# A change to a kernel

A Trainium2 kernel in raw Bass. Each change is traced through the code before it is run; then its result is given, and at the end why.

## The inputs

The reference program's inputs, by name, type and shape:

~~~text
x: float32 [128, 64, 256]
adj: float32 [128, 64, 64]
L0_gnn_W: float32 [256, 256]
L0_gnn_a: float32 [512, 1]
L0_ffn_Wg: float32 [256, 8]
L0_ffn_bg: float32 [8]
L0_ffn_W1: float32 [8, 256, 512]
L0_ffn_W3: float32 [8, 256, 512]
L0_ffn_W2: float32 [8, 512, 256]
~~~

## The kernel

This version passes the check below. Parts that the changes do not touch are left out, as marked.

~~~python
from contextlib import ExitStack
import concourse.bass as bass
from concourse import mybir
F32 = mybir.dt.float32
F16 = mybir.dt.float16
I32 = mybir.dt.int32
ALU = mybir.AluOpType
ACT = mybir.ActivationFunctionType
AX_X = mybir.AxisListType.X
RMAX = bass.bass_isa.ReduceOp.max
P = 128
class Chain:
    def __init__(self, eng, sem, per_round):
        self.eng, self.sem, self.per_round, self.n = eng, sem, per_round, 0
    def begin(self, rnd):
        self.base, self.n = rnd * self.per_round, 0
    def tick(self, ins):
        ins.then_inc(self.sem, 1)
        self.n += 1
    def settle(self):
        self.eng.wait_ge(self.sem, self.base + self.n)
    def link(self, ins):
        self.tick(ins)
        self.settle()
    def end(self):
        assert self.n == self.per_round, (self.n, self.per_round)
def after(eng, semaphore, value):
    if not (isinstance(value, int) and value <= 0):
        eng.wait_ge(semaphore, value)
class Group:
    def __init__(self, q, k):
        self.q, k = (q + k // 4, k % 4) if k // 4 else (q, k)
        self.number, self.pair = 4 * self.q + k, 2 * self.q + k // 2
        self.slot4, self.slot2, self.pair_slot = k, k % 2, k // 2
        self.known = isinstance(self.q, int)
    def exists(self, n):
        return not self.known or 0 <= self.number < n
def gat_moe_kernel(nc, x, adj, gat_w, gat_a, wg, bg, w1, w3, w2, out):
    NB, S, D = x.shape
    NE, _, HID = w1.shape
    T = NB * S
    KD, KH = D // P, HID // P
    G = 4
    H = 2
    NH = G // H
    NG = T // (G * P)
    NPAIR = NG // 2
    assert S == 64 and D == 256 and NE == 8 and NPAIR == NE
    TOPK = 2
# ... lines 50 to 56 stand in the diff
    assert (NT - 3) % UNROLL == 0
    WM = KD * HID
    WE = 6 * WM
    assert KH * D == WM
# ... lines 61 to 65 left out
    OOB = float(4 * T)
    x_rows = x.rearrange("b s d -> (b s) d")
    out_rows = out.rearrange("b s d -> (b s) d")
    x_v = x_rows.rearrange("(g j p) d -> g p j d", j=G, p=P)
    out_v = out_rows.rearrange("(g j p) d -> g p j d", j=G, p=P)
    adj_v = adj.rearrange("(g b) s t -> g s b t", b=2 * G)
    w1_v = w1.rearrange("e (k p) n -> e p k n", p=P)
# ... lines 73 to 80 stand in the diff
        def bank(name):
            return ctx.enter_context(nc.psum_tensor(name, [P, 512], F32))
        def sem(name):
            return ctx.enter_context(nc.semaphore(name))
        def sems(name, n=2):
            return [sem(f"{name}{i}") for i in range(n)]
# ... lines 87 to 90 left out
        lower = sb("lower", [P, P], F16)
        ones16 = sb("ones16", [P, P], F16)
# ... lines 93 to 116 left out
        xs = [sb(f"xs{i}", [P, G, D]) for i in range(4)]
# ... lines 118 to 122 left out
        nm2 = [sb(f"nm2{i}", [P, G]) for i in range(2)]
# ... lines 124 to 126 left out
        ve2, rs2 = ([b[1 - i][:, G:2 * G] for i in range(2)] for b in (ve, rs))
        nmr2 = [sb(f"nmr2{i}", [P, G]) for i in range(2)]
        xT = [sb(f"xT{i}", [P, H, KD, P]) for i in range(NH)]
        whs = [sb(f"whs{i}", [P, G, D + 2]) for i in range(2)]
# ... lines 131 to 138 left out
        exh = [sb(f"exh{i}", [P, H, D]) for i in range(NH)]
        uu = [sb(f"uu{i}", [P, H, D]) for i in range(NH)]
        x1s = [sb(f"x1s{i}", [P, G, D]) for i in range(2)]
        wgatT = x1s[0][:, 0:KD, :]
        rows = [sb(f"rows{i}", [P, 2 * G, ROW]) for i in range(2)]
# ... lines 144 to 164 left out
        ones8 = sb("ones8", [P, NE])
        cum = sb("cum", [P, NE])
        ef = sb("ef", [P, NT])
        jt = sb("jt", [P, NT])
# ... lines 169 to 171 left out
        woff = sb("woff", [P, (NT + 1) // 4, UNROLL + 1], I32)
        trev = sb("trev", [P, NT])
        sc = sb("sc", [P, 3, NE])
        isc = sb("isc", [P, NE, 3], I32)
        ihb = sb("ihb", [P, NE], I32)
        tsc = sb("tsc", [P, 3, NT])
        tsel = wst[:, :, 0:NT]
        xr = [rows[1][:, 2 * i:2 * i + 2, :] for i in range(4)]
        xhi = [rows[0][:, i, 0:D].bitcast(F16).rearrange("p (k t) -> p k t", k=KD) for i in range(2)]
        xlo = [rows[0][:, 2 + i, 0:D].bitcast(F16).rearrange("p (k t) -> p k t", k=KD) for i in range(2)]
        sil = [xs[0][:, 2 * i:2 * i + 2, :].rearrange("p a b -> p (a b)") for i in range(2)]
# ... lines 183 to 194 stand in the diff
        metas = [sb(f"metas{i}", [P, 2, META]) for i in range(2)]
        yidx = [sb(f"yidx{i}", [P, 2], I32) for i in range(4)]
        banks = [bank(f"bank{i}") for i in range(8)]
        ps_t1, ps_t2, ps_e, ps_l = banks[0], banks[1], banks[2], banks[3]
        ps_wh, ps_h = banks[4:6], banks[6:8]
        ps_a, ps_b, ps_y = banks[0:2], banks[2:4], banks[4:6]
# ... lines 201 to 204 left out
        pool_set = sem("pool_set")
        dve_set = sem("dve_set")
# ... lines 207 to 210 left out
        x_loaded = sems("x_loaded", 4)
        adj_loaded = sems("adj_loaded")
# ... lines 213 to 223 left out
        rstd_ready = sem("rstd_ready")
# ... lines 225 to 236 left out
        att_done = sem("att_done")
        ex_ready = sem("ex_ready")
        u_ready = sem("u_ready")
        x1_ready = sem("x1_ready")
# ... lines 241 to 248 left out
        sel_ready = sem("sel_ready")
        rank_done = sem("rank_done")
        ps_l_read = sem("ps_l_read")
# ... lines 252 to 258 stand in the diff
        w_loaded = sem("w_loaded")
        wmax_ready = sem("wmax_ready")
        wmaxa_ready = sem("wmaxa_ready")
        wscale_ready = sem("wscale_ready")
        whi_ready = sem("whi_ready")
        wlo_ready = sem("wlo_ready")
        cnt_ready = sem("cnt_ready")
        pads_written = sem("pads_written")
# ... lines 267 to 273 stand in the diff
        slots_ready = sem("slots_ready")
        mchain = sem("mchain")
        meta_copied = sem("meta_copied")
        a_done = sems("a_done")
        sil_ready = sems("sil_ready")
        b_done = sems("b_done")
        h_ready = sems("h_ready")
        hhi_ready = sems("hhi_ready")
# ... lines 282 to 292 stand in the diff
        def run_steps(eng, step):
            for k in range(-2, 6):
                step(0, k)
            with eng.Fori(1, NG // 4 - 1) as q:
# ... lines 297 to 302 left out
        def _(sp):
            sp.dma_start(wgat[:], gat_w.rearrange("(k p) n -> p k n", p=P)).then_inc(small_loaded, 16)
# ... lines 305 to 307 left out
            sp.dma_start(wg_sb[:], wg.rearrange("(k p) n -> p k n", p=P)).then_inc(small_loaded, 16)
            sp.dma_start(bg_sb[:], bg.rearrange("(a e) -> a e", a=1)).then_inc(small_loaded, 16)
            def load_weights(e):
                for m, v in enumerate((w1_v, w3_v, w2_v)):
                    sp.dma_start(wst[:, m, :].rearrange("p (k n) -> p k n", k=v.shape[2]),
                                 v[bass.ds(e, 1)].rearrange("e p k n -> (e p) k n")).then_inc(w_loaded, 16)
            def load_x(g):
                after(sp, u_ready, NH * (g.number - 3))
                sp.dma_start(xs[g.slot4][:], x_v[bass.ds(g.number, 1)].rearrange("a p j d -> (a p) j d"))\
                    .then_inc(x_loaded[g.slot4], 16)
            def load_adj(g):
# ... lines 319 to 335 stand in the diff
                r = sp.value_load(cnti[0:1, e:e + 1], min_val=e * REGION, max_val=e * REGION + T)
                sp.dma_start(disp[bass.ds(r, TP), :].rearrange("(p a) n -> p a n", a=2), padrow[:]).then_inc(pads_written, 16)
            sp.wait_ge(pads_written, 16 * (NE + 1))
            for p in range(4):
                sp.wait_ge(scattered[p], 16 * TOPK * G * NPAIR // 2)
            sp.wait_ge(table_ready, 1)
            def load_rows(t, s, first=False):
# ... lines 343 to 350 stand in the diff
                load_rows(t, t, True)
            with sp.Fori(1, NT // 4) as i:
                for s in range(4):
# ... lines 354 to 374 stand in the diff
            n = [0]
            def put(ins):
                n[0] += 1
                ins.then_inc(pool_set, 1)
            put(v.memset(ident[:], 0.0))
            put(v.memset(eye64[:], 0.0))
            put(v.memset(lower[:], 1.0))
# ... lines 382 to 392 stand in the diff
            v.affine_select(out=eye64[:], in_=eye64[:], compare_op=ALU.not_equal, fill=1.0, base=0,
                            pattern=[[-1, S]], channel_multiplier=1).then_inc(consts_ready, 1)
            pool.wait_ge(consts_ready, 2)
            v.affine_select(out=eye64[:], in_=eye64[:], compare_op=ALU.not_equal, fill=1.0, base=-S,
                            pattern=[[-1, S]], channel_multiplier=1).then_inc(consts_ready, 1)
            v.affine_select(out=lower[:], in_=lower[:], compare_op=ALU.is_gt, fill=0.0, base=0,
                            pattern=[[1, P]], channel_multiplier=-1).then_inc(consts_ready, 1)
            pool.wait_ge(consts_ready, 4)
            def rstds(front, back):
                cols, par = slice(0 if front.exists(NG) else G, 2 * G if back.exists(NG) else G), front.slot2
# ... lines 403 to 407 left out
                if front.exists(NG) or back.exists(NG):
                    v.tensor_tensor(rs[par][:, cols], ve[par][:, cols], half[:, cols], ALU.pow)\
                        .then_inc(rstd_ready, 1)
                if back.exists(NG):
                    pool.wait_ge(rstd_ready, back.number + 4)
                    v.tensor_tensor(nmr2[back.slot2][:], nm2[back.slot2][:], rs2[back.slot2], ALU.mult)\
                        .then_inc(nmr2_ready, 1)
            def dispatch(g, p, j):
# ... lines 416 to 419 left out
                for k in range(TOPK):
                    v.indirect_dma_start(disp, bass.IndirectOffsetOnAxis(ap=idx[g.pair_slot][k][:, j:j + 1], axis=0),
                                         rows[g.pair_slot][:, j, :], None, bounds_check=PADROW - 1,
                                         oob_is_err=False).then_inc(scattered[2 * g.pair_slot + p], 16)
# ... lines 424 to 427 left out
            def step(q, k):
# ... lines 429 to 442 left out
                else:
# ... lines 444 to 446 left out
                        dispatch(last, 1, 3)
                    if new.exists(NG):
                        dispatch(new, 0, 0)
# ... lines 450 to 469 stand in the diff
            def norm2(g, j):
                if j == 0:
                    act.wait_ge(nmr2_ready, g.number + 1)
                    after(act, scattered[g.slot4], 16 * TOPK * G * g.q)
                v.activation(rows[g.pair_slot][:, g.slot2 * G + j, 0:D], x1s[g.slot2][:, j, :], ACT.Identity,
                             bias=nmr2[g.slot2][:, j:j + 1], scale=rs2[g.slot2][:, j:j + 1]).then_inc(xn2_ready, 1)
# ... lines 476 to 482 stand in the diff
                v.activation(xT[c][:], ps_t1[:].rearrange("p (h k t) -> p h k t", h=H, k=KD), ACT.Copy)\
                    .then_inc(xT_ready, 1)
            def projected(g, j):
                act.wait_ge(wh_done, G * g.number + j + 1)
                after(act, ps_e_read, g.number - 1)
                after(act, att_done, G * (g.number - 2) + j + 1)
                if j == 0:
                    act.wait_ge(rstd_ready, g.number + 1)
                v.activation(whs[g.slot2][:, j, :], ps_wh[j % 2][:, 0:D + 2], ACT.Copy,
                             scale=rs1[g.slot2][:, j:j + 1]).then_inc(whs_ready, 1)
# ... lines 493 to 497 left out
            def xn2_turned(g, c):
                act.wait_ge(t2_done, NH * g.number + c + 1)
# ... lines 500 to 502 left out
            def gate_exp(g):
                act.wait_ge(dlt_ready, g.pair + 1)
                v.activation(exd[:], dlt[:], ACT.Exp).then_inc(exd_ready, 1)
            def split_weights(e, m):
                act.wait_ge(wscale_ready, e + 1)
                v.activation(wall[:, bass.ds(e * WE + 2 * m * WM, WM)], wst[:, m, :], ACT.Copy,
                             scale=sbits[:, bass.ds(e, 1), m:m + 1].rearrange("p a b -> p (a b)").bitcast(F32))\
# ... lines 510 to 542 left out
            def x_high(t, s, first):
                act.wait_ge(xt_done, t + 1)
                if not first:
                    act.wait_ge(b_done[1], t - 1)
                v.activation(xhi[s], ps_xt[:].rearrange("p (k t) -> p k t", k=KD), ACT.Copy).then_inc(xhi_ready, 1)
            def silu(t, c, first):
                if not first:
                    act.wait_ge(h_ready[c], t)
                wait_apart(act, a_done[c], t + 1)
                v.activation(sil[c], ps_a[c][:], ACT.Silu, scale=tsc[:, 0, bass.ds(t, 1)]).then_inc(sil_ready[c], 1)
            def h_high(t, s, c, first):
                act.wait_ge(h_ready[c], t + 1)
                if not first:
# ... lines 556 to 569 stand in the diff
                if more:
                    x_high(t + 2, s, False)
                if not last:
                    silu(t + 1, 0, False)
# ... lines 574 to 587 stand in the diff
                for k in range(UNROLL):
# ... lines 589 to 603 stand in the diff
            v.memset(ones16[:], 1.0).then_inc(dve_set, 1)
            v.memset(ones1[:], 1.0).then_inc(dve_set, 1)
            v.memset(means[:], 1.0 / D).then_inc(dve_set, 1)
            for b in range(2):
# ... lines 608 to 613 stand in the diff
            dve.wait_ge(bg_done, 1)
            v.tensor_copy(bgb[:], banks[6][:, 0:NE].unsqueeze(1).to_broadcast([P, 2 * G, NE])).then_inc(bgb_ready, 1)
            dve.wait_ge(cm_done, 1)
            v.tensor_tensor(waug[:, :, 0:D], wgat[:], banks[7][:, 0:D].unsqueeze(1).to_broadcast([P, KD, D]),
                            ALU.subtract).then_inc(wc_ready, 1)
            for k in range(KD):
# ... lines 620 to 627 stand in the diff
                    c.settle()
                    if nm is not None:
                        c.tick(v.tensor_tensor(sm[:, 0, :], st[:, :, 1], st[:, :, 4], ALU.add))
                    c.tick(v.tensor_tensor(sm[:, 1, :], st[:, :, 1], st[:, :, 4], ALU.subtract))
                    c.tick(v.tensor_tensor(sm[:, 2, :], st[:, :, 2], st[:, :, 5], ALU.add))
                for c, st, sm, ve, scale, ready, nm in sets:
                    c.settle()
                    if nm is not None:
                        c.tick(v.tensor_scalar(nm[:], sm[:, 0, :], -0.5, None, ALU.mult))
                    c.tick(v.tensor_scalar(sm[:, 4, :], sm[:, 2, :], scale / D, EPS * scale, ALU.mult, ALU.add))
                    c.tick(v.scalar_tensor_tensor(out=sm[:, 3, :], in0=sm[:, 1, :], scalar=0.25 * scale,
                                                  in1=sm[:, 1, :], op0=ALU.mult, op1=ALU.mult))
                for c, st, sm, ve, scale, ready, nm in sets:
                    c.settle()
                    v.tensor_tensor(ve, sm[:, 3, :], sm[:, 4, :], ALU.add).then_inc(ready, 1)
# ... lines 643 to 646 left out
            def stats1(g, j):
                if j == 0:
                    c1.begin(g.number)
                    dve.wait_ge(x_loaded[g.slot4], 16 * (g.q + 1))
                c1.tick(v.bn_stats(st1[:, j, :], xs[g.slot4][:, j, :]))
            def stats2(g, j):
                if j == 0:
                    c2.begin(g.number)
                dve.wait_ge(x1_ready, NH * g.number + j // H + 1)
                c2.tick(v.bn_stats(st2[:, j, :], x1s[g.slot2][:, j, :]))
            def penalty(g):
                p = g.slot2
                dve.wait_ge(adj_loaded[p], 16 * (2 * g.q + g.pair_slot + 1))
# ... lines 660 to 679 left out
            def inverse(g):
                dve.wait_ge(aexp_ready, G * (g.number + 1))
                c3.tick(v.reciprocal(ainv[:], asum[:]))
            def attention(g):
                c3.settle()
                after(dve, att_done, G * (g.number - 1))
                for b in range(2):
                    h = slice(b * S, (b + 1) * S)
                    v.tensor_tensor(pblk[g.slot2][h, :, h], pex[h, :, :],
                                    ainv[h, :].unsqueeze(2).to_broadcast([S, G, S]), ALU.mult).then_inc(pblk_ready, 1)
                c3.end()
            def residual(g, c):
# ... lines 692 to 703 stand in the diff
                if front.exists(NG):
                    after(dve, rstd_ready, front.number - 1)
                    sets.append((c1, st1, sm1, ve1[front.slot2], 1.0, var1_ready, None))
                if back.exists(NG):
                    sets.append((c2, st2, sm2, ve2[back.slot2], 1.0 / (XS * XS), var2_ready, nm2[back.slot2]))
                variances(sets)
            cT = Chain(dve, chaint, 0)
            cT.begin(0)
            def inverse_scales():
                dve.wait_ge(hbits_ready, NE)
                cT.tick(v.tensor_scalar(isc[:], sbits[:], -1.0, 254.0 * 2 ** 23, ALU.mult, ALU.add))
                cT.link(v.tensor_scalar(ihb[:], hbits[:], -1.0, 254.0 * 2 ** 23, ALU.mult, ALU.add))
                iscf, hbf_, ihbf = isc[:].bitcast(F32), hbits[:].bitcast(F32), ihb[:].bitcast(F32)
                cT.tick(v.tensor_scalar(sc[:, 0, :], iscf[:, :, 0], 1.0 / XS, None, ALU.mult))
# ... lines 718 to 730 stand in the diff
                dve.wait_ge(lg_done, 2 * NH * (it + 1))
                logits = ps_l[:, 0:2 * G * NE].rearrange("p (j e) -> p j e", j=2 * G)
                v.scalar_tensor_tensor(out=lg[:], in0=logits, scalar=1.0 / XS, in1=bgb[:], op0=ALU.mult, op1=ALU.add)\
                    .then_inc(ps_l_read, 1)
                dve.wait_ge(ps_l_read, it + 1)
                c4.link(v.tensor_reduce(m1[:], lg[:], AX_X, ALU.max))
                c4.link(v.tensor_tensor(eq[:], lg[:], m1[:].unsqueeze(2).to_broadcast([P, 2 * G, NE]), ALU.is_equal))
                c4.link(v.tensor_tensor(hit[:], eq[:], rev[:], ALU.mult))
                meta = rows[g.pair_slot][:, :, D:ROW]
                c4.link(v.tensor_reduce(meta[:, :, 0], hit[:], AX_X, ALU.max))
                c4.link(v.tensor_tensor(oh[0][:], rev[:], meta[:, :, 0:1].to_broadcast([P, 2 * G, NE]), ALU.is_equal))
                c4.link(v.scalar_tensor_tensor(out=lg2[:], in0=oh[0][:], scalar=-3e38, in1=lg[:], op0=ALU.mult,
                                               op1=ALU.add))
                c4.link(v.tensor_reduce(m2[:], lg2[:], AX_X, ALU.max))
                v.tensor_tensor(dlt[:], m2[:], m1[:], ALU.subtract).then_inc(dlt_ready, 1)
                c4.link(v.tensor_tensor(eq[:], lg2[:], m2[:].unsqueeze(2).to_broadcast([P, 2 * G, NE]), ALU.is_equal))
                c4.link(v.tensor_tensor(hit[:], eq[:], rev[:], ALU.mult))
                c4.link(v.tensor_reduce(r2[:], hit[:], AX_X, ALU.max))
                c4.link(v.tensor_tensor(oh[1][:], rev[:], r2[:].unsqueeze(2).to_broadcast([P, 2 * G, NE]), ALU.is_equal))
                v.tensor_tensor(sel[:], oh[0][:], oh[1][:], ALU.add).then_inc(sel_ready, 1)
                c4.end()
# ... lines 752 to 758 stand in the diff
                c5.link(v.tensor_scalar(den[:], exd[:], 1.0, None, ALU.add))
                c5.link(v.reciprocal(meta[:, :, 1], den[:]))
                c5.tick(v.tensor_tensor(meta[:, :, 2], meta[:, :, 1], exd[:], ALU.mult))
                v.tensor_scalar(tok[:], tok[:], float(2 * G * P), None, ALU.add).then_inc(meta_ready, 1)
                dve.wait_ge(rank_done, it + 1)
                rank = ps_e[:, R0:R0 + 2 * G * NE].rearrange("p (j e) -> p j e", j=2 * G)
                c5.link(v.tensor_tensor(slot[:], rank, cnt[:].unsqueeze(1).to_broadcast([P, 2 * G, NE]), ALU.add))
                v.tensor_tensor(cnt[:], cnt[:], ps_e[:, R1:R1 + NE], ALU.add).then_inc(ranks_read, 1)
                for k in range(TOPK):
                    v.tensor_tensor(pick[k][:], slot[:], oh[k][:], ALU.mult).then_inc(picked, 1)
                dve.wait_ge(picked, TOPK * (it + 1))
                for p in range(2):
                    after(dve, scattered[2 * g.pair_slot + p], 16 * TOPK * G * g.q)
                for k in range(TOPK):
                    with nc.allow_low_precision("row numbers are whole and below 2^24"):
                        v.tensor_reduce(idx[g.pair_slot][k][:], pick[k][:], AX_X, ALU.add).then_inc(meta_ready, 1)
                c5.end()
            def weights_max(it):
                dve.wait_ge(w_loaded, 48 * (it + 1))
                if not (isinstance(it, int) and it == 0):
                    dve.wait_ge(wmaxa_ready, it)
                v.tensor_reduce(wmax[:], wst[:], AX_X, ALU.max, apply_absolute_value=True).then_inc(wmax_ready, 1)
            def weights_scale(it):
                cw.begin(it)
                dve.wait_ge(wmaxa_ready, it + 1)
# ... lines 784 to 787 left out
                v.tensor_scalar(sbits[:, bass.ds(it, 1), :].rearrange("p a b -> p (a b)"), ebf[:], -1.0,
                                268.0 * 2 ** 23, ALU.mult, ALU.add).then_inc(wscale_ready, 1)
# ... lines 790 to 793 left out
            def weights_low(it, m):
                dve.wait_ge(whi_ready, 3 * it + m + 1)
# ... lines 796 to 800 left out
            def step(q, k):
# ... lines 802 to 820 left out
                if not odd and Group(q, k - 2).exists(NG):
                    weights_low(Group(q, k - 2).pair, 2)
                if here.exists(NG):
                    inverse(here)
                if not odd and Group(q, k - 4).exists(NG):
                    place(Group(q, k - 4))
# ... lines 827 to 834 stand in the diff
                    penalty(front)
                if back.exists(NG):
# ... lines 837 to 842 left out
                if odd and Group(q, k - 3).exists(NG):
                    route(Group(q, k - 3))
# ... lines 845 to 858 left out
            cT.link(v.tensor_tensor_scan(cum[:], ones8[:], ntf[:], 0.0, ALU.mult, ALU.add))
            cT.tick(v.tensor_scalar(ef[:], tio[:], cum[:, 0:1], None, ALU.is_ge))
            cT.link(v.tensor_scalar(tmp[:, 0:NT], tio[:], cum[:, 0:1], ntf[:, 0:1], ALU.is_ge, ALU.mult))
            cT.link(v.tensor_tensor(jt[:], tio[:], tmp[:, 0:NT], ALU.subtract))
            for e in range(1, NE):
                cT.tick(v.scalar_tensor_tensor(out=ef[:], in0=tio[:], scalar=cum[:, e:e + 1], in1=ef[:],
                                               op0=ALU.is_ge, op1=ALU.add))
                cT.link(v.tensor_scalar(tmp[:, 0:NT], tio[:], cum[:, e:e + 1], ntf[:, e:e + 1], ALU.is_ge, ALU.mult))
                cT.link(v.tensor_tensor(jt[:], jt[:], tmp[:, 0:NT], ALU.subtract))
            cT.link(v.tensor_scalar(rowf[:], ef[:], float(REGION), None, ALU.mult))
# ... lines 869 to 874 stand in the diff
            quads = tmp[:].rearrange("p (i k) -> p i k", k=UNROLL)
            nq = (NT + 1) // UNROLL
            for k in range(UNROLL - 1):
                cT.tick(v.tensor_scalar(woff[:, :, k], quads[:, :, k], float(WE), None, ALU.mult))
            cT.tick(v.tensor_scalar(woff[:, 0:nq - 1, UNROLL - 1], quads[:, 0:nq - 1, UNROLL - 1], float(WE), None,
                                    ALU.mult))
            cT.link(v.tensor_scalar(woff[:, 0:nq - 1, UNROLL], quads[:, 1:nq, 0], float(WE), None, ALU.mult))
            v.tensor_scalar(ef[:], tmp[:, 0:NT], 0.0, None, ALU.add).then_inc(table_ready, 1)
            dve.wait_ge(table_ready, 1)
            for m in range(3):
                cT.tick(v.tensor_scalar(tsc[:, m, :], ef[:], 0.0, sc[:, m, 0:1], ALU.is_equal, ALU.mult))
            for e in range(1, NE):
                for m in range(3):
                    cT.tick(v.tensor_scalar(tsel[:, m, :], ef[:], float(e), sc[:, m, e:e + 1], ALU.is_equal, ALU.mult))
# ... lines 889 to 895 stand in the diff
                dve.wait_ge(xr_loaded[s4], 16 * (i + 1))
                v.tensor_copy(metas[s][:], xr[s4][:, :, D:ROW]).then_inc(meta_copied, 1)
            def x_low(t, s):
# ... lines 899 to 924 stand in the diff
                dve.wait_ge(b_done[c], t + 1)
                if not first:
                    dve.wait_ge(hlo_ready[c], t)
                v.scalar_tensor_tensor(out=hh[c], in0=ps_b[c][:], scalar=tsc[:, 1, bass.ds(t, 1)], in1=sil[c],
                                       op0=ALU.mult, op1=ALU.mult).then_inc(h_ready[c], 1)
            def h_low(t, s, c):
# ... lines 931 to 943 stand in the diff
                s = k % 2
# ... lines 945 to 955 stand in the diff
            x_low(0, 0)
            meta_copy(0, 0, 0, 0, True)
# ... lines 958 to 964 stand in the diff
            for k in range(UNROLL):
                step(k, 0, k, first=True)
            with dve.Fori(1, (NT - 3) // UNROLL) as i:
                for k in range(UNROLL):
# ... lines 969 to 989 stand in the diff
            last.then_inc(cm_done, 1)
            pe.wait_ge(wc_ready, 1)
# ... lines 992 to 996 left out
            for m in range(KD):
                for k in range(KD):
                    last = v.matmul(ps_wh[m][:, 0:2], wgatT[:, k, m * P:(m + 1) * P], avec[:, :, k],
# ... lines 1000 to 1006 stand in the diff
                if g.slot2 == 1:
                    after(pe, ranks_read, Group(g.q, g.slot4 - 5).pair + 1)
                pe.wait_ge(pen_ready, g.number + 1)
                for j in range(G):
                    last = v.matmul(ps_e[:, j * S:(j + 1) * S],
                                    adjs[p][:, 2 * j:2 * j + 2, :].rearrange("s b t -> s (b t)"), ident[0:S, 0:S],
                                    start=(j == 0), stop=False, skip_group_check=True)
                last.then_inc(pen_done, 1)
                pe.wait_ge(diag_ready, g.number + 1)
# ... lines 1016 to 1027 stand in the diff
                after(pe, xT_ready, NH * g.number + c)
                for h in range(H):
                    for k in range(KD):
                        last = v.transpose(ps_t1[:, (h * KD + k) * P:(h * KD + k + 1) * P],
                                           xs[g.slot4][:, H * c + h, k * P:(k + 1) * P], ident[:])
                last.then_inc(t1_done, 1)
            def project(g, j):
                pe.wait_ge(xT_ready, NH * g.number + j // H + 1)
                after(pe, whs_ready, G * g.number + j - 1)
# ... lines 1037 to 1040 left out
            def turn_xn2(g, c):
                pe.wait_ge(xn2_ready, G * g.number + H * (c + 1))
# ... lines 1043 to 1048 left out
            def logits(g, c):
                pe.wait_ge(xn2T_ready, NH * g.number + c + 1)
# ... lines 1051 to 1058 left out
            def ranks(g):
# ... lines 1060 to 1064 left out
                for i in range(1, n):
                    v.matmul(ps_e[:, R0 + i * NE:R0 + n * NE], ones16[:],
                             sel[:, 0:n - i, :].rearrange("p j e -> p (j e)"), start=False, stop=(i == n - 1),
                             skip_group_check=True)
# ... lines 1069 to 1101 left out
            pe.wait_ge(table_ready, 1)
            pe.wait_ge(wlo_ready, 3 * NE)
            def x_turn(t, s4, i, first):
                pe.wait_ge(xr_loaded[s4], 16 * (i + 1))
# ... lines 1106 to 1112 left out
            def product(s, w, base, c, bank, done):
                for h in range(2):
                    dst = bank[:, h * TP:(h + 1) * TP]
                    col = (2 * c + h) * P
# ... lines 1117 to 1122 left out
                last.then_inc(done, 1)
# ... lines 1124 to 1132 left out
            def down(t, s, w, first):
                pe.wait_ge(hlo_ready[0], t + 1)
                pe.wait_ge(hlo_ready[1], t + 1)
                if not first:
                    pe.wait_ge(yr_ready[0], t - 1)
                    pe.wait_ge(yr_ready[1], t - 1)
# ... lines 1139 to 1196 left out
~~~

## The check

Each version is built for the chip and then run in the instruction-level simulator with its race detector on. The run must end, and the outputs must be finite and agree with the reference within bounds. A version can fail by a data race, a semaphore race, a deadlock, NaN or inf, wrong values, a read of memory that it has not written, or a refusal by the build. The simulator fills memory that was never written with NaN and refuses most reads of bytes that still belong to an earlier tile.

## Change 1, to the kernel above

~~~diff
--- before.py
+++ after.py
@@ -50,7 +50,7 @@
     TP = 2 * P
     REGION = T + TP
     PADROW = NE * REGION
-    META = 6
+    META = 4
     ROW = D + META
     NT = TOPK * T // TP + NE - 1
     UNROLL = 4
@@ -73,8 +73,6 @@
     w3_v = w3.rearrange("e (k p) n -> e p k n", p=P)
     w2_v = w2.rearrange("e (k p) n -> e p k n", p=P)
     disp = nc.dram_tensor("disp", [PADROW + TP, ROW], F32).ap()
-    ybuf = nc.dram_tensor("ybuf", [TOPK * T, D], F32).ap()
-    y_v = ybuf.rearrange("(k g j p) d -> k g p j d", k=TOPK, j=G, p=P)
     with ExitStack() as ctx:
         def sb(name, shape, dt=F32):
             return ctx.enter_context(nc.sbuf_tensor(name, shape, dt))
@@ -183,12 +181,11 @@
         hh = [xs[1][:, 2 * i:2 * i + 2, :].rearrange("p a b -> p (a b)") for i in range(2)]
         hhi = [exh[i][:].rearrange("p a b -> p (a b)").bitcast(F16).rearrange("p (k t) -> p k t", k=KH) for i in range(2)]
         hlo = [uu[i][:].rearrange("p a b -> p (a b)").bitcast(F16).rearrange("p (k t) -> p k t", k=KH) for i in range(2)]
-        yr = [x1s[i // 2][:, 2 * (i % 2):2 * (i % 2) + 2, :] for i in range(4)]
-        xpart = [xs[2][:, 2 * i:2 * i + 2, :] for i in range(2)]
-        back_to_x = [sb(f"back_to_x{i}", [P, 2, 2]) for i in range(2)]
-        y0s = xs
-        y1s = [x1s[0][:], x1s[1][:], whs[0][:, :, 0:D], whs[1][:, :, 0:D]]
-        second = [sb(f"second{i}", [P, 2]) for i in range(2)]
+        yr = [xs[2][:, 2 * i:2 * i + 2, :] for i in range(2)]
+        xg = [xs[3][:, 2 * i:2 * i + 2, :] for i in range(2)]
+        minus16 = sb("minus16", [1, H * D], F16)
+        before = sb("before", [P, NT])
+        need = sb("need", [P, NT], I32)
         scale_probe = sb("scale_probe", [P, 1])
         gsel = [sb(f"gsel{i}", [P, 2, 2]) for i in range(2)]
         gate = [sb(f"gate{i}", [P, 2]) for i in range(2)]
@@ -252,7 +249,6 @@
         ranks_read = sem("ranks_read")
         chain5 = sem("chain5")
         meta_ready = sem("meta_ready")
-        way_ready = sem("way_ready")
         picked = sem("picked")
         hbits_ready = sem("hbits_ready")
         scattered = sems("scattered", 4)
@@ -267,7 +263,8 @@
         table_ready = sem("table_ready")
         scales_ready = sem("scales_ready")
         xr_loaded = sems("xr_loaded", 4)
-        xpart_ready = sems("xpart_ready")
+        x1_stored = sems("x1_stored")
+        xg_loaded = sems("xg_loaded")
         xt_done = sem("xt_done")
         xhi_ready = sem("xhi_ready")
         xlo_ready = sem("xlo_ready")
@@ -282,11 +279,7 @@
         hlo_ready = sems("hlo_ready")
         y_done = sem("y_done")
         yr_ready = sems("yr_ready")
-        y_stored = sems("y_stored", 4)
-        f_y0 = sems("f_y0", 4)
-        f_y1 = sems("f_y1", 4)
-        f_done = sem("f_done")
-        f_stored = sems("f_stored", 4)
+        y_stored = sems("y_stored")
         def wait_apart(eng, s, value):
             eng.wait_ge(s, value)
             eng.sem_inc(passed, 1)
@@ -319,17 +312,23 @@
                 after(sp, pen_done, g.number - 1)
                 sp.dma_start(adjs[g.slot2][:], adj_v[bass.ds(g.number, 1)].rearrange("a s b t -> (a s) b t"))\
                     .then_inc(adj_loaded[g.slot2], 16)
+            def store_x1(g):
+                sp.wait_ge(x1_ready, NH * (g.number + 1))
+                sp.dma_start(out_v[bass.ds(g.number, 1)].rearrange("a p j d -> (a p) j d"), x1s[g.slot2][:])\
+                    .then_inc(x1_stored[g.slot2], 16)
             def step(q, k):
                 here = Group(q, k)
                 if Group(q, k + 2).exists(NG):
                     load_x(Group(q, k + 2))
+                if Group(q, k - 2).exists(NG):
+                    store_x1(Group(q, k - 2))
                 if Group(q, k + 1).exists(NG):
                     load_adj(Group(q, k + 1))
                 if k % 2 == 0 and here.exists(NG):
                     after(sp, wlo_ready, 3 * here.pair)
                     load_weights(here.pair)
             run_steps(sp, step)
-            sp.wait_ge(pool_set, 11)
+            sp.wait_ge(pool_set, 12)
             sp.dma_start(disp[PADROW:PADROW + TP, :].rearrange("(p a) n -> p a n", a=2), padrow[:]).then_inc(pads_written, 16)
             sp.wait_ge(cnt_ready, 1)
             for e in range(NE):
@@ -343,8 +342,6 @@
                 if not first:
                     sp.wait_ge(xt_done, t - 3)
                     sp.wait_ge(meta_copied, t - 3)
-                    sp.wait_ge(xpart_ready[0], t - 3)
-                    sp.wait_ge(xpart_ready[1], t - 3)
                 r = sp.value_load(rowi[0:1, bass.ds(t, 1)], min_val=0, max_val=PADROW)
                 sp.dma_start(xr[s], disp[bass.ds(r, TP), :].rearrange("(a p) n -> p a n", a=2)).then_inc(xr_loaded[s], 16)
             for t in range(4):
@@ -354,21 +351,6 @@
                     load_rows(4 * i + s, s)
             for t in range(NT // 4 * 4, NT):
                 load_rows(t, t % 4)
-            for s in range(4):
-                sp.wait_ge(y_stored[s], 32 * ((NT + 3 - s) // 4))
-            for j in range(2):
-                sp.wait_ge(yr_ready[j], NT)
-            def final_load(i, s, first=False):
-                g = 4 * i + s
-                if not first:
-                    sp.wait_ge(f_stored[s], 16 * i)
-                sp.dma_start(y0s[s][:], y_v[0, bass.ds(g, 1)].rearrange("a p j d -> (a p) j d")).then_inc(f_y0[s], 16)
-                sp.dma_start(y1s[s], y_v[1, bass.ds(g, 1)].rearrange("a p j d -> (a p) j d")).then_inc(f_y1[s], 16)
-            for s in range(4):
-                final_load(0, s, True)
-            with sp.Fori(1, NG // 4) as i:
-                for s in range(4):
-                    final_load(i, s)
         @block.gpsimd
         def _(pool):
             v = nc.gpsimd
@@ -382,11 +364,12 @@
             put(v.iota(rev[:], [[0, 2 * G], [-1, NE]], base=NE, channel_multiplier=0, allow_small_or_imprecise_dtypes=True))
             put(v.iota(tok[:], [[P, 2 * G]], base=0, channel_multiplier=1, allow_small_or_imprecise_dtypes=True))
             put(v.iota(tio[:], [[1, NT]], base=0, channel_multiplier=0, allow_small_or_imprecise_dtypes=True))
+            put(v.iota(before[:, 1:NT].rearrange("p (a b) -> p a b", b=2), [[32, NT // 2], [0, 2]], base=0, channel_multiplier=0, allow_small_or_imprecise_dtypes=True))
             put(v.iota(cnt[:], [[REGION, NE]], base=0, channel_multiplier=0, allow_small_or_imprecise_dtypes=True))
             put(v.iota(eio[:], [[REGION, NE]], base=0, channel_multiplier=0, allow_small_or_imprecise_dtypes=True))
             put(v.memset(half[:], -0.5))
             put(v.memset(padrow[:], 0.0))
-            pool.wait_ge(pool_set, 10)
+            pool.wait_ge(pool_set, 11)
             put(v.memset(padrow[:, :, D + 3:D + 4], OOB))
             v.affine_select(out=ident[:], in_=ident[:], compare_op=ALU.not_equal, fill=1.0, base=0,
                             pattern=[[-1, P]], channel_multiplier=1).then_inc(consts_ready, 1)
@@ -450,20 +433,39 @@
                         dispatch(new, 0, 1)
                     rstds(front2, back)
             run_steps(pool, step)
-            def scatter(t, s):
+            def gather(t):
                 pool.wait_ge(slots_ready, t + 1)
+                if t >= 2:
+                    pool.wait_ge(y_stored[t % 2], 32 * (t // 2))
+                if t == 1 or t == 2:
+                    pool.wait_ge(y_stored[(t - 1) % 2], 32)
+                if t >= 3:
+                    done = pool.value_load(need[0:1, t:t + 1], min_val=32, max_val=32 * NT)
+                    wait_apart(pool, y_stored[(t - 1) % 2], done)
                 for j in range(2):
-                    wait_apart(pool, yr_ready[j], t + 1)
-                    v.indirect_dma_start(ybuf, bass.IndirectOffsetOnAxis(ap=yidx[s][:, j:j + 1], axis=0), yr[s][:, j, :],
-                                         None, bounds_check=TOPK * T - 1, oob_is_err=False).then_inc(y_stored[s], 16)
-            with pool.Fori(0, NT // 4) as i:
-                for s in range(4):
-                    scatter(4 * i + s, s)
-            for t in range(NT // 4 * 4, NT):
-                scatter(t, t % 4)
+                    v.indirect_dma_start(xg[t % 2][:, j, :], None, out_rows,
+                                         bass.IndirectOffsetOnAxis(ap=yidx[t % 4][:, j:j + 1], axis=0),
+                                         bounds_check=T - 1, oob_is_err=False).then_inc(xg_loaded[t % 2], 16)
+            def scatter(t):
+                for j in range(2):
+                    pool.wait_ge(yr_ready[j], t + 1)
+                    v.indirect_dma_start(out_rows, bass.IndirectOffsetOnAxis(ap=yidx[t % 4][:, j:j + 1], axis=0),
+                                         yr[t % 2][:, j, :], None, bounds_check=T - 1,
+                                         oob_is_err=False).then_inc(y_stored[t % 2], 16)
+            pool.wait_ge(table_ready, 1)
+            for p in range(2):
+                pool.wait_ge(x1_stored[p], 16 * NG // 2)
+            gather(0)
+            for t in range(NT):
+                scatter(t)
+                if t + 1 < NT:
+                    gather(t + 1)
+            for p in range(2):
+                pool.wait_ge(y_stored[p], 32 * ((NT + 1 - p) // 2))
         @block.scalar
         def _(act):
             v = nc.scalar
+            act.wait_ge(dve_set, 11)
             for k in range(KD):
                 act.wait_ge(wT_done, k + 1)
                 v.activation(wgatT[:, k, :], banks[k][:, 0:D], ACT.Copy).then_inc(wT_copied, 1)
@@ -476,7 +478,8 @@
             def attended_exp(g, c):
                 after(act, u_ready, NH * g.number + c - 1)
                 act.wait_ge(att_done, G * g.number + H * (c + 1))
-                v.activation(exh[c][:], ps_h[c][:].rearrange("p (h d) -> p h d", h=H), ACT.Exp).then_inc(ex_ready, 1)
+                v.activation(exh[c][:], ps_h[c][:].rearrange("p (h d) -> p h d", h=H), ACT.Exp,
+                             bias=ones8[:, 0:1]).then_inc(ex_ready, 1)
             def x_turned(g, c):
                 act.wait_ge(t1_done, NH * g.number + c + 1)
                 after(act, wh_done, G * (g.number - 1) + H * (c + 1))
@@ -556,14 +559,6 @@
                     act.wait_ge(y_done, t - 1)
                 v.activation(hhi[s][:, 2 * c:2 * c + 2, :], hh[c].rearrange("p (k t) -> p k t", k=2), ACT.Copy)\
                     .then_inc(hhi_ready[c], 1)
-            def x_part(t, s, s4, first=False):
-                act.wait_ge(slots_ready, t + 1)
-                if not first:
-                    act.wait_ge(yr_ready[0], t - 1)
-                    act.wait_ge(yr_ready[1], t - 1)
-                for j in range(2):
-                    v.activation(xpart[s][:, j, :], xr[s4][:, j, 0:D], ACT.Identity, bias=back_to_x[s][:, 1, j:j + 1],
-                                 scale=back_to_x[s][:, 0, j:j + 1]).then_inc(xpart_ready[j], 1)
             act.wait_ge(scales_ready, 1)
             def step(t, k, first=False, more=True, last=False):
                 s = k % 2
@@ -574,14 +569,12 @@
                     h_high(t + 1, 1 - s, 0, first and k == 0)
                     silu(t + 1, 1, False)
                     h_high(t + 1, 1 - s, 1, first and k == 0)
-                    x_part(t + 1, 1 - s, (k + 1) % 4, first and k == 0)
             x_high(0, 0, True)
             x_high(1, 1, True)
             silu(0, 0, True)
             h_high(0, 0, 0, True)
             silu(0, 1, True)
             h_high(0, 0, 1, True)
-            x_part(0, 0, 0, True)
             for k in range(UNROLL):
                 step(k, k, first=True)
             with act.Fori(1, (NT - 3) // UNROLL) as i:
@@ -589,15 +582,6 @@
                     step(UNROLL * i + k, k)
             step(NT - 3, 0)
             step(NT - 2, 1, more=False)
-            def final_store(i, s):
-                act.wait_ge(f_done, 4 * i + s + 1)
-                act.dma_start(out_v[bass.ds(4 * i + s, 1)].rearrange("a p j d -> (a p) j d"), xs[s][:])\
-                    .then_inc(f_stored[s], 16)
-            with act.Fori(0, NG // 4) as i:
-                for s in range(4):
-                    final_store(i, s)
-            for s in range(4):
-                act.wait_ge(f_stored[s], 16 * (NG // 4))
         @block.vector
         def _(dve):
             v = nc.vector
@@ -608,6 +592,7 @@
                 v.memset(same_batch[b * S:(b + 1) * S, b * S:(b + 1) * S], 1.0).then_inc(dve_set, 1)
                 v.memset(same_batch[b * S:(b + 1) * S, (1 - b) * S:(2 - b) * S], 0.0).then_inc(dve_set, 1)
             v.memset(ones8[:], 1.0).then_inc(dve_set, 1)
+            v.memset(minus16[:], -1.0).then_inc(dve_set, 1)
             v.memset(pblk[0][:], 0.0).then_inc(dve_set, 1)
             v.memset(pblk[1][:], 0.0).then_inc(dve_set, 1)
             dve.wait_ge(small_loaded, 64)
@@ -620,8 +605,8 @@
                 dve.wait_ge(wa_done, k + 1)
                 v.tensor_scalar(waug[:, k, D:D + 2], ps_wh[k][:, 0:2], -1.0, None, ALU.mult).then_inc(waug_ready, 1)
             dve.wait_ge(consts_ready, 4)
-            dve.wait_ge(pool_set, 11)
-            dve.wait_ge(dve_set, 10)
+            dve.wait_ge(pool_set, 12)
+            dve.wait_ge(dve_set, 11)
             dve.wait_ge(bgb_ready, 1)
             def variances(sets):
                 for c, st, sm, ve, scale, ready, nm in sets:
@@ -692,12 +677,13 @@
                 p = g.slot2
                 if c == 0:
                     after(dve, xn2_ready, G * (g.number - 1))
+                    after(dve, x1_stored[p], 16 * (2 * g.q + g.slot4 // 2))
                 dve.wait_ge(ex_ready, NH * g.number + c + 1)
                 v.scalar_tensor_tensor(out=uu[c][:], in0=exh[c][:], scalar=1.0, in1=xs[g.slot4][:, H * c:H * (c + 1), :],
                                        op0=ALU.min, op1=ALU.add).then_inc(u_ready, 1)
                 dve.wait_ge(u_ready, NH * g.number + c + 1)
                 v.scalar_tensor_tensor(out=x1s[p][:, H * c:H * (c + 1), :],
-                                       in0=ps_h[c][:].rearrange("p (h d) -> p h d", h=H), scalar=0.0, in1=uu[c][:],
+                                       in0=ps_h[c][:].rearrange("p (h d) -> p h d", h=H), scalar=-1.0, in1=uu[c][:],
                                        op0=ALU.max, op1=ALU.add).then_inc(x1_ready, 1)
             def norm_variances(front, back):
                 sets = []
@@ -718,13 +704,6 @@
                 cT.tick(v.scalar_tensor_tensor(out=sc[:, 1, :], in0=iscf[:, :, 1], scalar=1.0 / XS, in1=hbf_,
                                                op0=ALU.mult, op1=ALU.mult))
                 cT.link(v.tensor_tensor(sc[:, 2, :], iscf[:, :, 2], ihbf, ALU.mult))
-            def way_back(g):
-                after(dve, scattered[g.slot4], 16 * TOPK * G * g.q)
-                dve.wait_ge(rstd_ready, g.number + 4)
-                meta = rows[g.pair_slot][:, g.slot2 * G:(g.slot2 + 1) * G, D:ROW]
-                v.reciprocal(meta[:, :, 4], rs2[g.slot2]).then_inc(way_ready, 1)
-                v.tensor_scalar(meta[:, :, 5], nm2[g.slot2][:], -1.0, -1.0, ALU.mult, ALU.add)\
-                    .then_inc(way_ready, 1)
             def route(g):
                 it = g.pair
                 c4.begin(it)
@@ -752,7 +731,6 @@
             def place(g):
                 it = g.pair
                 c5.begin(it)
-                dve.wait_ge(way_ready, 4 * (it + 1))
                 meta = rows[g.pair_slot][:, :, D:ROW]
                 dve.wait_ge(exd_ready, it + 1)
                 c5.tick(v.tensor_copy(meta[:, :, 3], tok[:]))
@@ -827,8 +805,6 @@
                 if back.exists(NG):
                     stats2(back, 0)
                     stats2(back, 1)
-                if Group(q, k - 2).exists(NG):
-                    way_back(Group(q, k - 2))
                 if here.exists(NG):
                     attention(here)
                 if front.exists(NG):
@@ -869,6 +845,8 @@
             cT.link(v.scalar_tensor_tensor(out=rowf[:], in0=jt[:], scalar=float(TP), in1=rowf[:], op0=ALU.mult,
                                            op1=ALU.add))
             cT.tick(v.tensor_scalar(rowi[:], rowf[:], float(PADROW), None, ALU.min))
+            cT.link(v.tensor_scalar(jt[:], jt[:], 0.0, 32.0, ALU.is_equal, ALU.mult))
+            cT.tick(v.tensor_tensor(need[:, 1:NT], jt[:, 1:NT], before[:, 1:NT], ALU.add))
             cT.tick(v.tensor_scalar(trev[:], ef[:], -1.0, float(NE), ALU.mult, ALU.add))
             cT.link(v.tensor_scalar(tmp[:, 0:NT], ef[:], float(NE - 1), None, ALU.min))
             cT.link(v.memset(woff[:], 0))
@@ -889,7 +867,7 @@
                 cT.settle()
                 cT.link(v.tensor_tensor(tsc[:], tsc[:], tsel, ALU.add))
             v.tensor_copy(scale_probe[:], tsc[:, 0, 0:1]).then_inc(scales_ready, 1)
-            cm = Chain(dve, mchain, 7)
+            cm = Chain(dve, mchain, 4)
             def meta_copy(t, s, s4, i, first=False):
                 if not first:
                     dve.wait_ge(slots_ready, t - 1)
@@ -899,26 +877,20 @@
                 dve.wait_ge(xhi_ready, t + 1)
                 v.tensor_tensor(xlo[s], ps_xt[:].rearrange("p (k t) -> p k t", k=KD), xhi[s],
                                 ALU.subtract).then_inc(xlo_ready, 1)
-            def slots(t, s, k, i, first=False):
+            def slots(t, s, k, first=False):
                 cm.begin(t)
                 dve.wait_ge(meta_copied, t + 1)
                 if not first:
-                    dve.wait_ge(xpart_ready[0], t - 1)
-                    dve.wait_ge(xpart_ready[1], t - 1)
-                after(dve, y_stored[k], 32 * i)
-                m0, mg0, mg1, mt, dev, mean = (metas[s][:, :, k] for k in range(META))
-                for n, col in enumerate((dev, mean)):
-                    cm.tick(v.scalar_tensor_tensor(out=back_to_x[s][:, n, :], in0=m0, scalar=trev[:, bass.ds(t, 1)],
-                                                   in1=col, op0=ALU.is_equal, op1=ALU.mult))
-                cm.tick(v.tensor_scalar(second[s][:], m0, trev[:, bass.ds(t, 1)], None, ALU.not_equal))
+                    dve.wait_ge(yr_ready[0], t - 1)
+                    dve.wait_ge(yr_ready[1], t - 1)
+                m0, mg0, mg1, mt = (metas[s][:, :, k] for k in range(META))
                 cm.tick(v.scalar_tensor_tensor(out=gsel[s][:, 0, :], in0=m0, scalar=trev[:, bass.ds(t, 1)], in1=mg0,
                                                op0=ALU.is_equal, op1=ALU.mult))
                 cm.link(v.scalar_tensor_tensor(out=gsel[s][:, 1, :], in0=m0, scalar=trev[:, bass.ds(t, 1)], in1=mg1,
                                                op0=ALU.not_equal, op1=ALU.mult))
                 cm.link(v.tensor_tensor(gate[s][:], gsel[s][:, 0, :], gsel[s][:, 1, :], ALU.add))
                 cm.tick(v.tensor_scalar(gate[s][:], gate[s][:], tsc[:, 2, bass.ds(t, 1)], None, ALU.mult))
-                v.scalar_tensor_tensor(out=yidx[k][:], in0=second[s][:], scalar=float(T), in1=mt, op0=ALU.mult,
-                                       op1=ALU.add).then_inc(slots_ready, 1)
+                v.tensor_copy(yidx[k][:], mt).then_inc(slots_ready, 1)
                 cm.end()
             def hidden(t, c, first):
                 dve.wait_ge(sil_ready[c], t + 1)
@@ -931,13 +903,14 @@
                 dve.wait_ge(hhi_ready[c], t + 1)
                 v.tensor_tensor(hlo[s][:, 2 * c:2 * c + 2, :], hh[c].rearrange("p (k t) -> p k t", k=2),
                                 hhi[s][:, 2 * c:2 * c + 2, :], ALU.subtract).then_inc(hlo_ready[c], 1)
-            def y_row(t, s, k, i):
+            def y_row(t, s, n):
                 dve.wait_ge(y_done, t + 1)
-                after(dve, y_stored[k], 32 * i)
+                after(dve, y_stored[s], 32 * n)
+                dve.wait_ge(xg_loaded[s], 32 * n + 32)
+                dve.wait_ge(mchain, 4 * t + 4)
                 for j in range(2):
-                    dve.wait_ge(xpart_ready[j], t + 1)
-                    v.scalar_tensor_tensor(out=yr[k][:, j, :], in0=ps_y[s][:, j * D:(j + 1) * D],
-                                           scalar=gate[s][:, j:j + 1], in1=xpart[s][:, j, :], op0=ALU.mult,
+                    v.scalar_tensor_tensor(out=yr[s][:, j, :], in0=ps_y[s][:, j * D:(j + 1) * D],
+                                           scalar=gate[s][:, j:j + 1], in1=xg[s][:, j, :], op0=ALU.mult,
                                            op1=ALU.add).then_inc(yr_ready[j], 1)
             dve.wait_ge(xn2_ready, G * NG)
             def step(t, i, k, first=False, more=True):
@@ -945,11 +918,11 @@
                 if more:
                     x_low(t + 2, s)
                 if not (first and k == 0):
-                    y_row(t - 1, 1 - s, (k - 1) % 4, i + (k - 1) // 4)
+                    y_row(t - 1, 1 - s, 2 * i + (k - 1) // 2)
                 if more:
                     meta_copy(t + 2, s, (k + 2) % 4, i + (k + 2) // 4)
                 hidden(t + 1, 0, False)
-                slots(t + 1, 1 - s, (k + 1) % 4, i + (k + 1) // 4, first and k == 0)
+                slots(t + 1, 1 - s, (k + 1) % 4, first and k == 0)
                 h_low(t + 1, 1 - s, 0)
                 hidden(t + 1, 1, False)
                 h_low(t + 1, 1 - s, 1)
@@ -958,7 +931,7 @@
             x_low(1, 1)
             meta_copy(1, 1, 1, 0, True)
             hidden(0, 0, True)
-            slots(0, 0, 0, 0, True)
+            slots(0, 0, 0, True)
             h_low(0, 0, 0)
             hidden(0, 1, True)
             h_low(0, 0, 1)
@@ -969,21 +942,14 @@
                     step(UNROLL * i + k, i, k)
             step(NT - 3, (NT - 3) // UNROLL, 0)
             step(NT - 2, (NT - 3) // UNROLL, 1, more=False)
-            y_row(NT - 2, 1, (NT - 2) % 4, (NT - 2) // 4)
-            y_row(NT - 1, 0, (NT - 1) % 4, (NT - 1) // 4)
-            def final_sum(i, s):
-                dve.wait_ge(f_y0[s], 16 * (i + 1))
-                dve.wait_ge(f_y1[s], 16 * (i + 1))
-                v.tensor_tensor(xs[s][:], xs[s][:], y1s[s], ALU.add).then_inc(f_done, 1)
-            with dve.Fori(0, NG // 4) as i:
-                for s in range(4):
-                    final_sum(i, s)
+            y_row(NT - 2, 1, (NT - 2) // 2)
+            y_row(NT - 1, 0, (NT - 1) // 2)
         @block.tensor
         def _(pe):
             v = nc.tensor
             pe.wait_ge(consts_ready, 4)
             pe.wait_ge(small_loaded, 64)
-            pe.wait_ge(dve_set, 10)
+            pe.wait_ge(dve_set, 11)
             v.matmul(banks[6][:, 0:NE], ones1[:], bg_sb[:], start=True, stop=True).then_inc(bg_done, 1)
             for k in range(KD):
                 last = v.matmul(banks[7][:, 0:D], means[:], wgat[:, k, :], start=(k == 0), stop=(k == KD - 1))
@@ -1000,7 +966,7 @@
                                     start=(k == 0), stop=(k == KD - 1))
                 last.then_inc(wa_done, 1)
             pe.wait_ge(waug_ready, KD)
-            pe.wait_ge(dve_set, 10)
+            pe.wait_ge(dve_set, 11)
             def penalties(g):
                 p = g.slot2
                 after(pe, ps_e_read, g.number)
@@ -1016,12 +982,13 @@
                 v.matmul(ps_e[:, 0:G * S], same_batch[:], diag[:].rearrange("p j s -> p (j s)"),
                          start=False, stop=True, skip_group_check=True).then_inc(bc_done, 1)
             def attend(g, j):
+                if j % H == 0:
+                    after(pe, x1_ready, NH * g.number + j // H - 1)
+                    v.matmul(ps_h[j // H][:], ones16[0:1, :], minus16[:], start=True, stop=False, skip_group_check=True)
                 if j == 0:
                     pe.wait_ge(pblk_ready, 2 * (g.number + 1))
-                if j % H == 0:
-                    after(pe, x1_ready, NH * g.number + j // H - 1)
                 v.matmul(ps_h[j // H][:, (j % H) * D:(j % H + 1) * D], pblk[g.slot2][:, j, :], whs[g.slot2][:, j, 0:D],
-                         start=True, stop=True).then_inc(att_done, 1)
+                         start=False, stop=True, skip_group_check=True).then_inc(att_done, 1)
             def turn_x(g, c):
                 if c == 0:
                     pe.wait_ge(x_loaded[g.slot4], 16 * (g.q + 1))
~~~

### Trace

**Step 1. Hunks in order.**
- META goes 6→4, so ROW is 260. `ybuf` is dropped.
- `yr` becomes two slots in `xs[2]`, and `xg` two slots in `xs[3]`. `minus16`, `before` and `need` are new.
- Semaphores: `x1_stored` and `xg_loaded` are new, and `y_stored` has 2. `way_ready`, `xpart_ready` and `f_*` go.
- SP: `store_x1` is new, `pool_set` is awaited at 12, `load_rows` loses two waits, and the final loads go.
- Pool: iota of `before`, then unrolled `gather`/`scatter` on `out_rows`.
- ACT: waits `dve_set` 11, Exp gets bias `ones8[:, 0:1]`, and `x_part` and the final stores go.
- DVE: memset of `minus16`, residual wait and scalar -1.0, `way_back` removed, `need` computed, chain of 4, shorter `slots`, new `y_row`, no final sum.
- PE: a K=1 matmul of -1 opens each `ps_h` bank.

**Step 2. Counts.** T = NG·G·P = 16·4·128 = 8192, so NT = 64 + 7 = 71. `pool_set` gets 3 memsets, rev, tok, tio, before, cnt, eio, half and padrow, which is 11, and the OOB memset makes 12. The waits 11 and 12 agree. `dve_set` gets 3 + 4 + ones8 + minus16 + 2 pblk = 11. `before[:, 1:71]` has 70 elements, viewed as 35×2; its iota pattern is `[[32, 35], [0, 2]]`. The `slots` chain is tick, link, link, tick = 4, which equals `Chain(dve, mchain, 4)`.

**Step 3. META.** The meta columns in use are 0 to 3. `padrow[:, :, D + 3:D + 4]` is still the token column. `place` and `route` write columns 0 to 3, so no scattered byte is unwritten. The 4-way unpack fits.

**Step 4. Arithmetic of the residual.** The bank now holds h-1. Exp(h-1+1) = exp(h), and `max(h-1, -1)` = max(h,0)-1. The sum is min(exp h,1) + x + max(h,0) - 1, the ELU residual without the old +1. The old mean column subtracted that 1. LayerNorm does not see a constant shift. ACT reads `ones8` only after `dve_set` 11.

**Step 5. PE opening matmul.** `ones16[0:1, :]` and `minus16[:]` are both F16 with one partition, N = 512, one bank. start=True sets the written bits over all 512 columns (the Trainium skill's PSUM page: a later matmul without first_mm adds where the bit is set). The two head matmuls, start=False on disjoint halves, each add once. Could the matmul, now ahead of the `pblk_ready` wait, overwrite a bank in use? For (g,c) it waits `x1_ready` ≥ 2g+c-1, exactly the residual of (g-1,c), which comes after ACT's Exp through `ex_ready`. For g=0, c=0 the wait is skipped and bank 6 held the bias broadcast that DVE reads into `bgb`. `penalties(0)` must be issued before `attend(0,0)`, since pblk(0) depends on it. It waits `pen_ready`, produced after `dve.wait_ge(bgb_ready, 1)`. That closes it.

**Step 6. store_x1 and DVE.** Residual(g) waits `x1_stored[p]` ≥ 16·(2q + slot4//2) = 16·(g//2). For g=2 it is 16, for g=9 it is 64, for g=15 it is 112, each the count of prior stores of that parity. Could SP block in a cycle? SP step n stores group n-2 and waits x1_ready 2(n-1). Just before, `load_x(n+2)` already waits u_ready 2(n-1). The x1 instruction directly follows that u on DVE, so the new wait adds no dependency on a later load. In the tail the steady pattern repeats without the load. `load_adj(n+1)` comes after the store, and which group `penalty(front)` names stands in a line left out. Where `load_x(n+2)` is issued, the u_ready wait was ahead of it before too, and requires the same DVE progress. Pool waits 128 = 16·8 on each parity before gathering.

**Step 7. Removed way_back.** It waited `scattered[g.slot4]` before meta was rewritten. Does `route` now race with older scatters from the same `rows`? `route` waits lg_done for both groups of the pair. That comes through PE from `xn2_ready`, and ACT's `norm2` has `after(act, scattered[g.slot4], 16 * TOPK * G * g.q)` for each group. So meta 0 and the columns of `place` stay ordered.

`way_back` also waited rstd_ready. When front no longer exists (front 16, back 13) `variances` rewrites `ve2` and `nm2` without an rstd wait. Residual(13) waits xn2_ready ≥ 48, groups up to 11. norm2(11) waits nmr2_ready 12, and Pool issues that product after rstd_ready ≥ 15, the power that read the same `ve` half. For backs 14 and 15 the chain is the same, one and two later. Closed.

**Step 8. Gather ordering in DRAM.** For t, `y_stored[t % 2]` ≥ 32·(t//2) covers t-2 and older of that parity. `need[t]` = 32·((t-1)//2), plus 32 if jt = 0. At t=3 that is 32 or 64, at t=36 it is 544 or 576, at t=70 it is 1088 or 1120. The larger value includes scatter t-1. The smaller leaves t-1 in flight, but then t and t-1 belong to one expert, and TOPK picks distinct experts, so a token occurs once there and the rows differ. t=1 and t=2 wait for everything. Tiles past the total hold only pad rows (OOB 32768 > T-1).

Can in-flight increments falsify a count? Scatter t-1 is issued after gather(t-1), which waited 32·((t-1)//2) on that semaphore, so t-3 had landed. The smaller wait is already met. The wait with a register value goes through `wait_apart`. How the detector treats partly overlapping indirect accesses is not printed. The row sets are truly disjoint.

**Step 9. need.** `jt` is rewritten after `rowf` was linked, and `need` is a tick after a link. Later links and `table_ready` follow it, and Pool waits `table_ready` before `value_load`. Column 0 is unwritten and never read (t ≥ 3). Values lie within min 32 and max 2272. The unrolled loop makes 68 `value_load`s on Pool. Register capacity is not shown.

**Step 10. Buffers in the expert phase.** `xg[t%2]` is refilled by gather(t+2) after scatter(t) completed, which followed y_row(t). OOB rows leave old finite x in `xg`, and their stores are dropped. `yr[s]` is rewritten at t after `y_stored[s]` ≥ 32·(t//2). The third argument is `2 * i + (k - 1) // 2`: for t-1 = 4i-1 it gives 2i-1. The last calls give 34 for 69 and 35 for 70, with xg_loaded 1152 = 36 gathers. `yidx[k]` lost its wait, but slots(t+4) follows y_row(t+2), which waits for scatter t. `gate` is covered by `mchain` ≥ 4t+4 for the read and by `yr_ready` ≥ t-1 for the rewrite.

**Step 11. Cycle in the expert phase.** y_row(t) needs gather(t), which needs slots(t) (DVE step t-1) and scatter(t-1), which needs y_row(t-1) (DVE step t). y_row(t) is in DVE step t+1. All are earlier. The last waits, 32·36 and 32·35, match 36 even and 35 odd tiles.

**Step 12. Legality and space.** y_row has one PSUM tensor input. The gather is issued on Pool with an SBUF destination. Growth is about 1.6 KB less what META and the dropped tiles free, so it is small.

**Step 13. Weighing.** No fault was found. The riskiest access is gather(t) from `out_rows` beside scatter(t-1), closed by `need`'s jt term together with the distinct tokens of one expert. The remaining doubt is the builder's registers and the detector's view of the register wait. A pass is forecast.

Verdict before the run: it passes the check (chance of passing: 77 in 100).

### Result

The version passed the check. It also gave the right result on a Trainium2 chip.

## Why change 1 passed

A near version read memory that it had not written, or went out of bounds:

~~~text
RuntimeError: Attempt to read data for sbuf tensor before (id: 116) accessed memory that's partially uninitialized
~~~

From that version to this one:

~~~diff
--- before.py
+++ after.py
@@ -847,5 +847,5 @@
             cT.tick(v.tensor_scalar(rowi[:], rowf[:], float(PADROW), None, ALU.min))
             cT.link(v.tensor_scalar(jt[:], jt[:], 0.0, 32.0, ALU.is_equal, ALU.mult))
-            cT.tick(v.tensor_tensor(need[:], jt[:], before[:], ALU.add))
+            cT.tick(v.tensor_tensor(need[:, 1:NT], jt[:, 1:NT], before[:, 1:NT], ALU.add))
             cT.tick(v.tensor_scalar(trev[:], ef[:], -1.0, float(NE), ALU.mult, ALU.add))
             cT.link(v.tensor_scalar(tmp[:, 0:NT], ef[:], float(NE - 1), None, ALU.min))
~~~

The place most easily broken is the read of `before`. Its only printed writer is the Pool iota on `before[:, 1:NT]`: 70 columns, viewed as 35 pairs, so column 0 of the 71 is never written. The DVE add `need[:, 1:NT], jt[:, 1:NT], before[:, 1:NT]` reads exactly the written columns. The near version added the full `need[:]`, `jt[:]`, `before[:]`. Its message names the SBUF tensor `before` and "partially uninitialized", which is column 0, the one column the two adds treat differently. The rule comes from the check: a read of unwritten memory can fail the run, even if the result is never used. `need[0:1, t:t + 1]` is loaded only for t >= 3, so column 0 of `need` is not consumed in either version.

The values are right too. `need[t]` is 32·((t-1)//2), which covers scatters through t-3, plus 32 for scatter t-1 when `jt` is 0, the first tile of an expert. Within one expert a token occurs once, because `route` picks two different experts, so an unfinished scatter t-1 touches other rows of `out_rows` than gather t.

The trace in hindsight. The forecast was right. Step 8 decided the DRAM order, with waits 32 or 64 at t=3 and 1088 or 1120 at t=70, recounted and correct. One gap: step 9 says "Column 0 is unwritten and never read (t ≥ 3)", which concerns `need`. It does not say that the add must also skip column 0 of `before`, although step 2 counted the 70 written columns. Step 6 met a left-out line for `penalty(front)`. Step 8 left the detector's view of partly overlapping indirect accesses open, and step 9 the registers for 68 `value_load`s. The pass settles that build and check accept all of these; the right result on a Trainium2 chip is a separate run.

To carry over. When a new table is filled over a slice such as `[:, 1:NT]`, compare the written columns with the columns of every instruction that reads the table, including elements whose results nobody uses.
